# A change to a kernel

A Trainium2 kernel in raw Bass. Each change is traced through the code before it is run; then its result is given, and at the end why.

## The inputs

From the reference program:

~~~python
kernel_name = 'mk_conv_seq_d2_conv_nchw512_6b88d6'
~~~

The reference program's inputs, by name, type and shape:

~~~text
x: float32 [8, 512, 32, 32]
L0_conv_gn_weight: float32 [512]
L0_conv_gn_bias: float32 [512]
L0_conv_qkv_w: float32 [1536, 512]
L0_conv_qkv_b: float32 [1536]
L0_conv_out_w: float32 [512, 512]
L0_conv_out_b: float32 [512]
L1_conv_w_qkv: float32 [1536, 512, 1, 1]
L1_conv_w_dw: float32 [1536, 1, 5, 5]
L1_conv_w_pw: float32 [1536, 8, 1, 1]
L1_conv_w_proj: float32 [512, 1024, 1, 1]
~~~

## The kernel

This version passes the check below. Parts that the changes do not touch are left out, as marked.

~~~python
from contextlib import ExitStack
import numpy as np
import concourse.bass as bass
from concourse import mybir
P = 128
F32 = mybir.dt.float32
F32R = mybir.dt.float32r
ALU = mybir.AluOpType
ACT = mybir.ActivationFunctionType
AX_X = mybir.AxisListType.X
NB, C, H, W = 8, 512, 32, 32
L = H * W
CB = C // P
NHEAD, CH = 8, 64
PAIRS = NHEAD // 2
QB = L // P
GN_EPS = 1e-5
TAPS = 5
PAD = TAPS // 2
HP = H + 2 * PAD
DIM = 8
HEADS_SET = P // DIM
SETS = C // P
BLOCKS = 3 * SETS
ATT_EPS = 1e-15
HALF = 512
UNITS = NHEAD * QB
NW = P + HEADS_SET
FILL0 = 6
TAP_STEPS = TAPS * TAPS
CONV_STEPS = TAP_STEPS + 1
CHAIN = [1 if i < 3 else (0 if i % 2 else 1) for i in range(TAP_STEPS)]
CHUNK = [6, 5, 5, 5, 5]
def layer1_chunks():
    chunks = []
    for m in range(BLOCKS + 1):
        for r in range(len(CHUNK)):
            groups = []
            j, t = divmod(m, 3)
            if r == 0 and m > 0:
                groups += [("PW", m - 1, h) for h in range(2)]
            if r == 1 and m + 1 < BLOCKS:
                groups += [("P1", m + 1, h) for h in range(2)]
            if m < BLOCKS and t == 1:
                if r == 0:
                    groups += [("TK", j, h) for h in range(2)]
                if r == 2:
                    groups += [("TV", j, h) for h in range(2)]
                if r == 3:
                    groups += [("VK", 0, j)]
                if r == 4:
                    groups += [("NUM", 0, j, g) for g in range(3)]
            if m < BLOCKS and t == 2 and r == 1:
                groups += [("TB", 0, j, h) for h in range(2)]
            if t == 0 and m > 0:
                if r == 2:
                    groups += [("VK", 1, j - 1)]
                if r == 3:
                    groups += [("NUM", 1, j - 1, g) for g in range(3)]
                if r == 4:
                    groups += [("TB", 1, j - 1, h) for h in range(2)]
            lo = sum(CHUNK[:r])
            steps = [("CONV", m, i) for i in range(lo, lo + CHUNK[r])] if m < BLOCKS else []
            if groups or steps:
                chunks.append((groups, steps))
    return chunks
def timeline(l0, l1):
    chunks = layer1_chunks() if l1 else []
    total = len(chunks)
    done = [0]
    out = []
    def take(upto):
        part = ([], [])
        while done[0] < min(upto, total):
            g, s = chunks[done[0]]
            part[0].extend(g)
            part[1].extend(s)
            done[0] += 1
        return part
    if l1:
        out += [("P1", 0, 0), ("P1", 0, 1)]
    if l0:
        out += [("STATS",), ("MEAN",), ("VAR",)]
        first = [("V", i) for i in range(QB)] + [("QK", 0, t, h) for t in range(2) for h in range(2)]
        for i, step in enumerate(first):
            out.append(step)
            g, s = take((i + 1) * FILL0 // len(first))
            out += g + s
        out += [("S", 0), ("MAX", 0), ("EXP", 0)]
        for n in range(UNITS):
            g, s = take(FILL0 + -(-(n + 1) * (total - FILL0) // (UNITS - 1)))
            k = (len(s) + 1) // 2
            last_of_pair = n % (2 * QB) == 2 * QB - 1
            nxt = n + 1 < UNITS
            if nxt and last_of_pair:
                out += [("QK", (n + 1) // (2 * QB), t, h) for t in range(2) for h in range(2)]
            if n % 4 == 3:
                out.append(("RECIP", n // 4))
            if nxt:
                out += [("S", n + 1), ("MAX", n + 1)]
            out += s[:k] + g
            if nxt:
                out.append(("EXP", n + 1))
            if n % 4 == 0 and n > 0:
                out.append(("AV", n // 4 - 1))
            out.append(("T", n))
            out += s[k:]
        out.append(("AV", UNITS // 4 - 1))
    else:
        g, s = take(0)
    while done[0] < total:
        g, s = take(done[0] + 1)
        out += g + s
    if l1:
        out += [("PROJ", i) for i in range(2 * CB)]
    if l0:
        out += [("OUT", i) for i in range(2 * CB)]
    return out
GROUPS = ("P1", "MEAN", "VAR", "V", "QK", "PW", "TK", "TV", "VK", "NUM", "TB", "AV", "PROJ", "OUT")
def build(nc, x, w0qk, w0v, w0out, w1, wproj, pw, dw, gnw, gnb, qk_bias, v_bias, out_bias,
          identity, block_mask, head_mask, ones, out):
    STEPS = {f: timeline(*f) for f in ((True, False), (True, True), (False, True))}
    INDEX = {}
    for f, steps in STEPS.items():
        INDEX[f] = {s: i for i, s in enumerate([s for s in steps if s[0] in GROUPS])}
    G0, G1 = len(INDEX[True, False]), len(INDEX[False, True])
    assert len(INDEX[True, True]) == G0 + G1 and G0 % 2 == 0 and G1 % 2 == 0
    FIRST, BOTH, LAST = (True, False), (True, True), (False, True)
    ctx = ExitStack()
    with ctx:
        def sb(name, shape, dt=F32):
            return ctx.enter_context(nc.sbuf_tensor(name, shape, dt))
        def psum(name, shape):
            return ctx.enter_context(nc.psum_tensor(name, shape, F32))
        def sem(name):
            return ctx.enter_context(nc.semaphore(name))
        class Signal:
            def __init__(self, name, l0, l1, by=1):
                self.sem, self.l0, self.l1, self.by = sem(name), l0, l1, by
            def value(self, it, n):
                if isinstance(it, int):
                    k = self.l0 * min(it, NB) + self.l1 * max(it - 1, 0)
                    return (k + n) * self.by
                return it * ((self.l0 + self.l1) * self.by) + (n - self.l1) * self.by
        def positive(v):
            return not (isinstance(v, int) and v <= 0)
        w_small = sb("w_small", [P, CB, C])
# ... lines 148 to 166 left out
        probs = [sb(f"probs{i}", [P, L]) for i in range(2)]
        pt = sb("pt", [P, 2, QB, 2 * P])
        x1 = sb("x1", [P, CB, L])
# ... lines 170 to 190 left out
        gn_a = sb("gn_a", [P, CB])
        gn_nb = sb("gn_nb", [P, CB])
        wproj_sb = pt[:, :, :, :].rearrange("p a b c -> p (a b c)").rearrange("p (b n) -> p b n", b=2 * SETS)
        x_res = [probs[0][:, i * HALF:(i + 1) * HALF] for i in range(2)]
        y_out = [probs[1][:, i * HALF:(i + 1) * HALF] for i in range(2)]
        scores = [psum(f"scores{i}", [P, L]) for i in range(2)]
        pt_ps = psum("pt_ps", [P, QB, P])
        bank = [psum(f"bank{i}", [P, HALF]) for i in range(2)]
        const_in = sem("const_in")
        w0out_pre = sem("w0out_pre")
        setup_dve = sem("setup_dve")
        setup_pe = sem("setup_pe")
        x_in = Signal("x_in", 1, 0, 16)
        w0v_in = Signal("w0v_in", 1, 0, 16)
        w0qk_in = Signal("w0qk_in", PAIRS, 0, 16)
        w0out_in = Signal("w0out_in", 1, 0, 16)
        w1_in = Signal("w1_in", 0, SETS, 16)
        wproj_in = Signal("wproj_in", 0, 1, 16)
        x_res_in = [Signal(f"x_res_in{i}", CB, 0, 16) for i in range(2)]
        out_sent = [Signal(f"out_sent{i}", 0, CB, 16) for i in range(2)]
        product = Signal("product", G0, G1)
        emptied = [Signal(f"emptied{i}", G0 // 2, G1 // 2) for i in range(2)]
        scores_full = Signal("scores_full", UNITS, 0)
        max_done = Signal("max_done", UNITS, 0)
        bias_done = Signal("bias_done", UNITS, 0)
        exp_done = Signal("exp_done", UNITS, 0)
        pt_full = Signal("pt_full", UNITS, 0)
# ... lines 218 to 221 left out
        high_done = Signal("high_done", 4 * PAIRS, 0)
# ... lines 223 to 230 left out
        def products(f, it, step):
            return product.value(it, INDEX[f][step] + 1)
        def copies(f, it, *steps):
            last = {}
            for g in sorted(INDEX[f][s] for s in steps):
                last[g % 2] = g
            return [(b, emptied[b].value(it, g // 2 + 1)) for b, g in last.items()]
        block = ctx.enter_context(nc.Block())
        @block.sync
        def _(sp):
            for dst, src in ((pw_dense, pw), (dw_sb, dw), (gnw_sb, gnw), (gnb_sb, gnb), (qkb_sb, qk_bias),
                             (vb_sb, v_bias), (outb_sb, out_bias), (ident, identity), (bdmask, block_mask),
                             (hmask, head_mask), (mean_w, ones)):
                sp.dma_start(dst[:], src).then_inc(const_in, 16)
            def load_x(it):
                src = x[bass.ds(it, 1)] if not isinstance(it, int) else x[it:it + 1]
                sp.dma_start(u[:], src.rearrange("a (k p) t -> p (a k) t", p=P)).then_inc(x_in.sem, 16)
            def load_w0qk(j):
                sp.dma_start(w0qk_sb[:], w0qk[j]).then_inc(w0qk_in.sem, 16)
            def load_w1(j):
                sp.dma_start(w1_sb[:], w1[j]).then_inc(w1_in.sem, 16)
            load_x(0)
            sp.dma_start(w_small[:], w0v).then_inc(w0v_in.sem, 16)
            load_w0qk(0)
            load_w1(0)
            sp.dma_start(wproj_sb[:, 0:CB, :], w0out).then_inc(w0out_pre, 16)
            def iteration(it, f, more):
                l0, l1 = f
                if l0:
                    sp.wait_ge(product.sem, products(f, it, ("V", QB - 1)))
                    sp.dma_start(w_small[:], w0out).then_inc(w0out_in.sem, 16)
                for j in range(PAIRS):
                    if l0 and (j + 1 < PAIRS or more):
                        sp.wait_ge(product.sem, products(f, it, ("QK", j, 1, 1)))
                        load_w0qk((j + 1) % PAIRS)
                        if j + 1 == PAIRS:
                            load_x(it + 1)
                    if l1 and (j + 1 < SETS or l0):
                        sp.wait_ge(product.sem, products(f, it, ("P1", 3 * j + 2, 1)))
                        load_w1((j + 1) % SETS)
                if l1:
                    if l0:
                        sp.wait_ge(product.sem, products(f, it, ("AV", UNITS // 4 - 1)))
                    sp.dma_start(wproj_sb[:], wproj).then_inc(wproj_in.sem, 16)
                if l0:
                    for i in range(2 * CB):
                        if i < 2:
                            sp.wait_ge(pt_full.sem, pt_full.value(it, UNITS))
                        else:
                            for which, count in copies(f, it, ("OUT", i - 2)):
                                sp.wait_ge(emptied[which].sem, count)
                        ob, h = divmod(i, 2)
                        src = x[bass.ds(it, 1)] if not isinstance(it, int) else x[it:it + 1]
                        src = src[:, ob * P:(ob + 1) * P, h * HALF:(h + 1) * HALF]
                        sp.dma_start(x_res[i % 2], src.rearrange("a p t -> (a p) t"))\
                            .then_inc(x_res_in[i % 2].sem, 16)
                    if more:
                        sp.wait_ge(product.sem, products(f, it, ("OUT", 2 * CB - 1)))
                        sp.dma_start(w_small[:], w0v).then_inc(w0v_in.sem, 16)
            iteration(0, FIRST, True)
            with sp.Fori(1, NB - 1) as it:
                iteration(it, BOTH, True)
            iteration(NB - 1, BOTH, False)
            iteration(NB, LAST, False)
        @block.tensor
        def _(pe):
            mm = nc.tensor.matmul
            pe.wait_ge(const_in, 16 * 11)
            pe.wait_ge(w0out_pre, 16)
            for ob in range(CB):
                for j in range(PAIRS):
# ... lines 302 to 305 left out
            def group(it, f, step):
# ... lines 307 to 312 left out
                    pe.wait_ge(stats_done.sem, stats_done.value(it, 1 if kind == "MEAN" else 2))
                    rhs = mv[:, 0:1] if kind == "MEAN" else gn[:, 1:2]
                    last = mm(b[:, 0:1], mean_w[:], rhs, start=True, stop=True)
                elif kind == "V":
                    tb = step[1]
                    if tb == 0:
                        pe.wait_ge(u_ready.sem, u_ready.value(it, 1))
                        pe.wait_ge(w0v_in.sem, w0v_in.value(it, 1))
                    for k in range(CB):
                        last = mm(b[:], u[:, k, tb * P:(tb + 1) * P], w_small[:, k, :],
                                  start=(k == 0), stop=(k == CB - 1))
                elif kind == "QK":
                    _, j, t, h = step
                    if t == 0 and h == 0:
                        pe.wait_ge(w0qk_in.sem, w0qk_in.value(it, j + 1))
                    for k in range(CB):
                        last = mm(b[:], w0qk_sb[:, k, t, :], u[:, k, h * HALF:(h + 1) * HALF],
# ... lines 330 to 403 left out
                elif kind == "TB":
                    _, s, j, h = step
                    for which, count in copies(f, it, *[("NUM", s, j, g3) for g3 in ((0, 1) if h == 0 else (2,))]):
                        pe.wait_ge(emptied[which].sem, count)
                    for i in range(4):
                        last = nc.tensor.transpose(b[:, i * P:(i + 1) * P], num_t[:, 4 * h + i, :], ident[:])
                elif kind == "PROJ":
                    ob, h = divmod(step[1], 2)
                    if step[1] == 0:
                        pe.wait_ge(wproj_in.sem, wproj_in.value(it, 1))
                        for which, count in copies(f, it, *[("TB", s, j, hh) for s in range(2) for j in range(SETS) for hh in range(2)]):
                            pe.wait_ge(emptied[which].sem, count)
                    for k in range(2 * SETS):
                        last = mm(b[:], wproj_sb[:, k, ob * P:(ob + 1) * P], feat[:, k, h * HALF:(h + 1) * HALF],
                                  start=(k == 0), stop=(k == 2 * SETS - 1))
                last.then_inc(product.sem, 1)
            def iteration(it, f):
                for step in STEPS[f]:
                    if step[0] in GROUPS:
                        group(it, f, step)
                    elif step[0] == "S":
                        n = step[1]
                        j, qb, hd = n // (2 * QB), n // 2 % QB, n % 2
                        if positive(exp_done.value(it, n - 1)):
                            pe.wait_ge(exp_done.sem, exp_done.value(it, n - 1))
                        if n % (2 * QB) == 0:
                            for which, count in copies(f, it, *[("QK", j, t, h) for t in range(2) for h in range(2)]):
                                pe.wait_ge(emptied[which].sem, count)
                            pe.wait_ge(twice_done.sem, twice_done.value(it, 2 * j + 2))
                        for h in range(2):
                            for part in range(2):
                                last = mm(scores[hd][:, h * HALF:(h + 1) * HALF], q_st[:, hd, qb * P:(qb + 1) * P],
                                          k_st[:, hd, part, h * HALF:(h + 1) * HALF],
                                          start=(part == 0), stop=(part == 1))
                        last.then_inc(scores_full.sem, 1)
                    elif step[0] == "T":
                        n = step[1]
                        pe.wait_ge(exp_done.sem, exp_done.value(it, n + 1))
                        if positive(pt_copied.value(it, n)):
                            pe.wait_ge(pt_copied.sem, pt_copied.value(it, n))
                        for kb in range(QB):
                            last = nc.tensor.transpose(pt_ps[:, kb, :], probs[n % 2][:, kb * P:(kb + 1) * P], ident[:])
                        last.then_inc(pt_full.sem, 1)
            iteration(0, FIRST)
            with pe.Fori(1, NB) as it:
                iteration(it, BOTH)
            iteration(NB, LAST)
        @block.scalar
        def _(act):
            act.wait_ge(const_in, 16 * 11)
            def fn(dst, src, func, **kw):
                return nc.scalar.activation(dst, src, func, **kw)
            def iteration(it, f):
                for step in STEPS[f]:
                    kind = step[0]
                    g = INDEX[f].get(step)
                    if kind == "EXP":
                        n = step[1]
                        act.wait_ge(max_done.sem, max_done.value(it, n + 1))
                        fn(exp_bias[:, n % 4:n % 4 + 1], neg_max[:, n % 4:n % 4 + 1], ACT.Copy, scale=CH ** -0.5)\
                            .then_inc(bias_done.sem, 1)
                        act.wait_ge(bias_done.sem, bias_done.value(it, n + 1))
                        if n >= 2:
                            act.wait_ge(pt_full.sem, pt_full.value(it, n - 1))
                        fn(probs[n % 2][:], scores[n % 2][:], ACT.Exp, bias=exp_bias[:, n % 4:n % 4 + 1],
                           scale=CH ** -0.5, accum_out=row_sum[:, n % 16:n % 16 + 1]).then_inc(exp_done.sem, 1)
                    elif kind == "T":
                        n = step[1]
                        act.wait_ge(pt_full.sem, pt_full.value(it, n + 1))
                        fn(pt[:, n % 2, :, n // 2 % 2 * P:(n // 2 % 2 + 1) * P], pt_ps[:], ACT.Copy)\
                            .then_inc(pt_copied.sem, 1)
                    elif kind == "AV":
                        c = step[1]
                        act.wait_ge(inv_done.sem, inv_done.value(it, c + 1))
                        fn(inv_wide[:], inv_sum[:, c % 2, :].unsqueeze(2).broadcast_to((P, 4, CH)), ACT.Copy)\
                            .then_inc(wide_done.sem, 1)
                        act.wait_ge(product.sem, products(f, it, step))
                        if c > 0:
                            for which, count in copies(f, it, ("AV", c - 1)):
                                act.wait_ge(emptied[which].sem, count)
                        fn(inv_q[:], bank[g % 2][:, 2 * P:4 * P], ACT.Copy).then_inc(inv_q_done.sem, 1)
                    elif kind == "V":
                        act.wait_ge(product.sem, products(f, it, step))
                        tb = step[1]
                        fn(vy[:, 1:PAIRS + 1, tb * P:(tb + 1) * P],
# ... lines 489 to 534 left out
                        else:
                            last = fn(feat[:, SETS * step[1] + step[2], cols], src, ACT.Copy)
                        last.then_inc(emptied[g % 2].sem, 1)
                    elif kind == "PROJ":
                        i = step[1]
                        ob, h = divmod(i, 2)
                        for which, count in copies(f, it, step):
                            act.wait_ge(emptied[which].sem, count)
                        dst = out[bass.ds(it - 1, 1)] if not isinstance(it, int) else out[it - 1:it]
                        dst = dst[:, ob * P:(ob + 1) * P, h * HALF:(h + 1) * HALF]
                        act.dma_start(dst.rearrange("a p t -> (a p) t"), y_out[i % 2]).then_inc(out_sent[i % 2].sem, 16)
                        if i == 2 * CB - 1:
                            for s in out_sent:
                                act.wait_ge(s.sem, s.value(it, CB))
            iteration(0, FIRST)
            with act.Fori(1, NB) as it:
                iteration(it, BOTH)
            iteration(NB, LAST)
        @block.gpsimd
        def _(pool):
            pool.wait_ge(setup_dve, 1)
            with pool.Fori(0, NB) as it:
                pool.wait_ge(var_done.sem, it + 1)
                nc.gpsimd.tensor_tensor(gn[:, 3:4], gn[:, 4:5], gn[:, 5:6], ALU.pow).then_inc(std_done.sem, 1)
        @block.vector
        def _(dve):
# ... lines 561 to 574 left out
            def iteration(it, f):
                links = [0]
                def link(ins):
                    links[0] += 1
                    ins.then_inc(link_done.sem, 1)
                    dve.wait_ge(link_done.sem, link_done.value(it, links[0]))
                for step in STEPS[f]:
                    kind = step[0]
                    g = INDEX[f].get(step)
                    if kind == "MAX":
                        n = step[1]
                        dve.wait_ge(scores_full.sem, scores_full.value(it, n + 1))
                        v.tensor_reduce(neg_max[:, n % 4:n % 4 + 1], scores[n % 2][:], AX_X, ALU.max, negate=True)\
                            .then_inc(max_done.sem, 1)
# ... lines 589 to 613 left out
                                dve.wait_ge(product.sem, products(f, it, ("PW", m - 2, 1)))
# ... lines 615 to 629 left out
                    elif kind == "VAR":
# ... lines 631 to 638 left out
                        for k in range(CB):
# ... lines 640 to 642 left out
                            else:
                                link(v.tensor_scalar(u[:, k, :], u[:, k, :], gn_a[:, k:k + 1], gn_nb[:, k:k + 1],
                                                     ALU.mult, ALU.subtract))
                        v.tensor_copy(gn[:, 0:1], bank[g % 2][:, 0:1]).then_inc(emptied[g % 2].sem, 1)
                        v.tensor_copy(mv[:, 0:1], gn_a[:, 0:1]).then_inc(u_ready.sem, 1)
                    elif kind == "QK":
                        _, j, t, h = step
                        dve.wait_ge(high_done.sem, high_done.value(it, 4 * j + 2 * t + h + 1))
                        cols = slice(h * HALF, (h + 1) * HALF)
                        for hd in range(2):
                            high = (q_st[0:CH, hd, cols] if t == 0 else k_st[0:CH, hd, 0, cols]).bitcast(F32)
# ... lines 654 to 687 left out
                    elif kind == "PROJ":
                        i = step[1]
                        ob, h = divmod(i, 2)
                        dve.wait_ge(product.sem, products(f, it, step))
                        if i >= 2:
                            dve.wait_ge(out_sent[i % 2].sem, out_sent[i % 2].value(it, i // 2))
                        v.tensor_tensor(y_out[i % 2], bank[g % 2][:], x1[:, ob, h * HALF:(h + 1) * HALF], ALU.add)\
                            .then_inc(emptied[g % 2].sem, 1)
                    elif kind == "OUT":
                        i = step[1]
                        ob, h = divmod(i, 2)
                        dve.wait_ge(product.sem, products(f, it, step))
                        dve.wait_ge(x_res_in[i % 2].sem, x_res_in[i % 2].value(it, i // 2 + 1))
                        v.scalar_tensor_tensor(x1[:, ob, h * HALF:(h + 1) * HALF], bank[g % 2][:], outb2[:, ob:ob + 1],
                                               x_res[i % 2], ALU.add, ALU.add).then_inc(emptied[g % 2].sem, 1)
                assert links[0] == (LINKS0 if f[0] else 0) + (LINKS1 if f[1] else 0), links
            iteration(0, FIRST)
            with dve.Fori(1, NB) as it:
                iteration(it, BOTH)
            iteration(NB, LAST)
def kernel(x, L0_conv_gn_weight, L0_conv_gn_bias, L0_conv_qkv_w, L0_conv_qkv_b, L0_conv_out_w, L0_conv_out_b,
           L1_conv_w_qkv, L1_conv_w_dw, L1_conv_w_pw, L1_conv_w_proj):
    import concourse.bacc as bacc
    from concourse.bass_utils import run_bass_kernel_spmd
    def lay(a):
        return np.ascontiguousarray(a)
    def per_block(a):
        return lay(np.asarray(a).reshape(-1, P).T)
    x, qkv_w, qkv_b = np.asarray(x), np.asarray(L0_conv_qkv_w), np.asarray(L0_conv_qkv_b)
    w_t = qkv_w.T.reshape(CB, P, 3, PAIRS, P)
    order = np.arange(3 * C).reshape(SETS, HEADS_SET, 3, DIM).transpose(0, 2, 1, 3).reshape(-1)
    w1 = np.asarray(L1_conv_w_qkv).reshape(3 * C, C)[order].reshape(SETS, 3, P, CB, P)
    bias = qkv_b[:2 * C].reshape(2, NHEAD, CH).transpose(2, 1, 0)
    arrays = {
        "x": lay(x.reshape(NB, C, L)),
        "w0qk": lay(w_t[:, :, 0:2].transpose(3, 1, 0, 2, 4)),
        "w0v": lay(w_t[:, :, 2].reshape(CB, P, C).transpose(1, 0, 2)),
        "w0out": lay(np.asarray(L0_conv_out_w).T.reshape(CB, P, C).transpose(1, 0, 2)),
        "w1": lay(w1.transpose(0, 4, 3, 1, 2)),
        "wproj": lay(np.asarray(L1_conv_w_proj).reshape(C, 2 * C).T.reshape(2 * SETS, P, C).transpose(1, 0, 2)),
        "pw": lay(np.asarray(L1_conv_w_pw).reshape(3 * C, DIM)[order].reshape(BLOCKS, HEADS_SET, DIM, DIM)
                  .transpose(1, 3, 0, 2).reshape(P, BLOCKS, DIM)),
        "dw": lay(np.asarray(L1_conv_w_dw).reshape(3 * C, TAPS * TAPS)[order].reshape(BLOCKS, P, -1)
                  .transpose(1, 0, 2)),
        "gnw": per_block(L0_conv_gn_weight),
        "gnb": per_block(L0_conv_gn_bias),
        "qk_bias": lay(np.concatenate([bias, bias], 0)),
        "v_bias": per_block(qkv_b[2 * C:]),
        "out_bias": per_block(L0_conv_out_b),
        "identity": np.eye(P, dtype=np.float32),
        "block_mask": np.kron(np.eye(HEADS_SET), np.ones((DIM, DIM))).astype(np.float32),
        "head_mask": np.kron(np.eye(HEADS_SET), np.ones((DIM, 1))).astype(np.float32),
        "ones": np.full((P, P), 1.0 / P, np.float32),
    }
    nc = bacc.Bacc("TRN2", target_bir_lowering=False, num_devices=1, dynamic_dma_scratch_size=1024)
    args = {n: nc.dram_tensor(f"in_{n}", a.shape, F32, kind="ExternalInput").ap() for n, a in arrays.items()}
    out = nc.dram_tensor("out_0", (NB, C, L), F32, kind="ExternalOutput").ap()
    build(nc, out=out, **args)
    r = run_bass_kernel_spmd(nc, [{f"in_{n}": a for n, a in arrays.items()}], core_ids=[0])
    return r.results[0]["out_0"].reshape(NB, C, H, W)
~~~

## The check

Each version is built for the chip and then run in the instruction-level simulator with its race detector on. The run must end, and the outputs must be finite and agree with the reference within bounds. A version can fail by a data race, a semaphore race, a deadlock, NaN or inf, wrong values, a read of memory that it has not written, or a refusal by the build. The simulator fills memory that was never written with NaN and refuses most reads of bytes that still belong to an earlier tile. The race detector takes semaphore waits and drains, with what follows from them, as order. Queue order serves between TensorE's matmuls and transposes, except in the row-tile case below; on another engine it does not order a compute instruction's write after an earlier compute instruction's read, whatever the distance. It also counts as data races, when nothing orders them, two engines on one PSUM bank and 32-partition quadrant, reads included; two matmuls from different row tiles of one tiling mode into one bank and quadrant; and two Pool instructions in which different Q7 cores both read or both write the same 16 partitions, the cores being counted from each operand's start partition. A wait on an engine's compute instruction covers its earlier compute instructions. Most reads of SBUF or PSUM bytes last written under another tensor's name are refused, padding included.

## Change 1, to the kernel above

~~~diff
--- before.py
+++ after.py
@@ -26,7 +26,7 @@
 HALF = 512
 UNITS = NHEAD * QB
 NW = P + HEADS_SET
-FILL0 = 6
+FILL_FIRST, FILL_LAST = 20, 5
 TAP_STEPS = TAPS * TAPS
 CONV_STEPS = TAP_STEPS + 1
 CHAIN = [1 if i < 3 else (0 if i % 2 else 1) for i in range(TAP_STEPS)]
@@ -34,98 +34,121 @@
 def layer1_chunks():
     chunks = []
     for m in range(BLOCKS + 1):
-        for r in range(len(CHUNK)):
-            groups = []
-            j, t = divmod(m, 3)
-            if r == 0 and m > 0:
-                groups += [("PW", m - 1, h) for h in range(2)]
-            if r == 1 and m + 1 < BLOCKS:
-                groups += [("P1", m + 1, h) for h in range(2)]
-            if m < BLOCKS and t == 1:
-                if r == 0:
-                    groups += [("TK", j, h) for h in range(2)]
-                if r == 2:
-                    groups += [("TV", j, h) for h in range(2)]
-                if r == 3:
-                    groups += [("VK", 0, j)]
-                if r == 4:
-                    groups += [("NUM", 0, j, g) for g in range(3)]
-            if m < BLOCKS and t == 2 and r == 1:
-                groups += [("TB", 0, j, h) for h in range(2)]
-            if t == 0 and m > 0:
-                if r == 2:
-                    groups += [("VK", 1, j - 1)]
-                if r == 3:
-                    groups += [("NUM", 1, j - 1, g) for g in range(3)]
-                if r == 4:
-                    groups += [("TB", 1, j - 1, h) for h in range(2)]
+        j, t = divmod(m, 3)
+        window = [[] for _ in CHUNK]
+        if t != 2 and m < BLOCKS:
+            window[1].append(("P1", m + 1, 0))
+            window[3].append(("P1", m + 1, 1))
+        if t == 1:
+            window[0] += [("PW", m - 1, 0), ("PW", m - 1, 1), ("TK", j, 0)]
+            window[1] += [("TK", j, 1)]
+            if m > 1:
+                window[2] += [("TB", 1, j - 1, h) for h in range(2)]
+            window[4] += [("TV", j, 0), ("TV", j, 1)]
+        if t == 2:
+            window[0] += [("VK", 0, j)]
+            window[1] += [("NUM", 0, j, 0), ("NUM", 0, j, 1)]
+            window[2] += [("NUM", 0, j, 2), ("PW", m - 1, 0)]
+            window[3] += [("PW", m - 1, 1)]
+            if m + 1 < BLOCKS:
+                window[2].insert(1, ("P1", m + 1, 0))
+                window[3].insert(0, ("P1", m + 1, 1))
+            window[4] += [("TB", 0, j, h) for h in range(2)]
+        if t == 0 and m > 0:
+            last = m == BLOCKS
+            window[0] += [("PW", m - 1, 0), ("PW", m - 1, 1)]
+            window[2] += [("VK", 1, j - 1)]
+            window[3] += [("NUM", 1, j - 1, 0)]
+            window[4] += [("NUM", 1, j - 1, 1), ("NUM", 1, j - 1, 2)]
+            if last:
+                window[4] += [("TB", 1, j - 1, h) for h in range(2)]
+        for r, groups in enumerate(window):
             lo = sum(CHUNK[:r])
             steps = [("CONV", m, i) for i in range(lo, lo + CHUNK[r])] if m < BLOCKS else []
             if groups or steps:
                 chunks.append((groups, steps))
     return chunks
-def timeline(l0, l1):
+GROUPS = ("P1", "MEAN", "VAR", "V", "QK", "PW", "TK", "TV", "VK", "NUM", "TB", "AV", "PROJ", "OUT")
+BY_VECTOR = ("VK", "NUM", "PROJ", "OUT")
+def timeline(l0, l1, l2):
     chunks = layer1_chunks() if l1 else []
-    total = len(chunks)
-    done = [0]
-    out = []
+    done, out = [0], []
+    def add(groups, steps):
+        steps, late = list(steps), []
+        per = -(-len(steps) // max(1, len(groups)))
+        for g in groups:
+            out.append(g)
+            part, steps = steps[:per], steps[per:]
+            out.extend(part[:1])
+            out.extend(late)
+            late = [("COPY", g)] if g[0] in BY_VECTOR else []
+            out.extend(part[1:])
+        out.extend(steps[:1] + late + steps[1:])
     def take(upto):
-        part = ([], [])
-        while done[0] < min(upto, total):
-            g, s = chunks[done[0]]
-            part[0].extend(g)
-            part[1].extend(s)
+        groups, steps = [], []
+        while done[0] < min(upto, len(chunks)):
+            groups += chunks[done[0]][0]
+            steps += chunks[done[0]][1]
             done[0] += 1
-        return part
+        return groups, steps
     if l1:
         out += [("P1", 0, 0), ("P1", 0, 1)]
     if l0:
-        out += [("STATS",), ("MEAN",), ("VAR",)]
-        first = [("V", i) for i in range(QB)] + [("QK", 0, t, h) for t in range(2) for h in range(2)]
-        for i, step in enumerate(first):
-            out.append(step)
-            g, s = take((i + 1) * FILL0 // len(first))
-            out += g + s
+        out.append(("STATS",))
+    first = [("PROJ", i) for i in range(2 * CB)] if l2 else []
+    if l0:
+        first.insert(min(1, len(first)), ("MEAN",))
+        first.insert(min(3, len(first)), ("VAR",))
+        first += [("V", i) for i in range(QB)] + [("QK", 0, t, h) for t in (1, 0) for h in range(2)]
+    for i, step in enumerate(first):
+        g, s = take((i + 1) * FILL_FIRST // len(first))
+        add([step] + g, s)
+    if l0:
         out += [("S", 0), ("MAX", 0), ("EXP", 0)]
+        rest = len(chunks) - done[0] - FILL_LAST
+        begun = done[0]
         for n in range(UNITS):
-            g, s = take(FILL0 + -(-(n + 1) * (total - FILL0) // (UNITS - 1)))
-            k = (len(s) + 1) // 2
-            last_of_pair = n % (2 * QB) == 2 * QB - 1
+            g, s = take(begun + (n + 1) * rest // UNITS if l1 else 0)
             nxt = n + 1 < UNITS
-            if nxt and last_of_pair:
-                out += [("QK", (n + 1) // (2 * QB), t, h) for t in range(2) for h in range(2)]
+            if nxt and n % (2 * QB) == 2 * QB - 1:
+                out += [("QK", (n + 1) // (2 * QB), t, h) for t in (1, 0) for h in range(2)]
+            if nxt:
+                out.append(("S", n + 1))
+            k = len(s) // 2
+            add(g[:len(g) // 2], s[:k])
+            if nxt:
+                out.append(("MAX", n + 1))
+            add(g[len(g) // 2:], s[k:-1])
             if n % 4 == 3:
-                out.append(("RECIP", n // 4))
-            if nxt:
-                out += [("S", n + 1), ("MAX", n + 1)]
-            out += s[:k] + g
+                out += [("RECIP", n // 4), ("WIDE", n // 4)]
+            if n % 4 == 0 and n > 0:
+                out.append(("AV", n // 4 - 1))
             if nxt:
                 out.append(("EXP", n + 1))
+            out += s[-1:] if k or s else []
             if n % 4 == 0 and n > 0:
-                out.append(("AV", n // 4 - 1))
+                out.append(("COPY", ("AV", n // 4 - 1)))
             out.append(("T", n))
-            out += s[k:]
-        out.append(("AV", UNITS // 4 - 1))
-    else:
-        g, s = take(0)
-    while done[0] < total:
+        out += [("AV", UNITS // 4 - 1), ("COPY", ("AV", UNITS // 4 - 1))]
+        for i in range(2 * CB):
+            g, s = take(done[0] + 1 if i % 2 else 0)
+            add([("OUT", i)] + g, s)
+    while done[0] < len(chunks):
         g, s = take(done[0] + 1)
-        out += g + s
-    if l1:
-        out += [("PROJ", i) for i in range(2 * CB)]
-    if l0:
-        out += [("OUT", i) for i in range(2 * CB)]
+        add(g, s)
     return out
-GROUPS = ("P1", "MEAN", "VAR", "V", "QK", "PW", "TK", "TV", "VK", "NUM", "TB", "AV", "PROJ", "OUT")
 def build(nc, x, w0qk, w0v, w0out, w1, wproj, pw, dw, gnw, gnb, qk_bias, v_bias, out_bias,
           identity, block_mask, head_mask, ones, out):
-    STEPS = {f: timeline(*f) for f in ((True, False), (True, True), (False, True))}
+    FLAGS = [(True, False, False), (True, True, False), (True, True, True), (False, True, True), (False, False, True)]
+    BEGIN, SECOND, STEADY, DRAIN, END = FLAGS
+    STEPS = {f: timeline(*f) for f in FLAGS}
     INDEX = {}
     for f, steps in STEPS.items():
         INDEX[f] = {s: i for i, s in enumerate([s for s in steps if s[0] in GROUPS])}
-    G0, G1 = len(INDEX[True, False]), len(INDEX[False, True])
-    assert len(INDEX[True, True]) == G0 + G1 and G0 % 2 == 0 and G1 % 2 == 0
-    FIRST, BOTH, LAST = (True, False), (True, True), (False, True)
+    G0, G2 = len(INDEX[BEGIN]), len(INDEX[END])
+    G1 = len(INDEX[SECOND]) - G0
+    assert len(INDEX[STEADY]) == G0 + G1 + G2 and G0 % 2 == 0 and G1 % 2 == 0 and G2 % 2 == 0
+    x1_dram = nc.dram_tensor("x1_dram", (NB, C, L), F32, kind="Internal").ap()
     ctx = ExitStack()
     with ctx:
         def sb(name, shape, dt=F32):
@@ -135,13 +158,13 @@
         def sem(name):
             return ctx.enter_context(nc.semaphore(name))
         class Signal:
-            def __init__(self, name, l0, l1, by=1):
-                self.sem, self.l0, self.l1, self.by = sem(name), l0, l1, by
+            def __init__(self, name, l0, l1, l2=0, by=1):
+                self.sem, self.l0, self.l1, self.l2, self.by = sem(name), l0, l1, l2, by
             def value(self, it, n):
                 if isinstance(it, int):
-                    k = self.l0 * min(it, NB) + self.l1 * max(it - 1, 0)
+                    k = self.l0 * min(it, NB) + self.l1 * min(max(it - 1, 0), NB) + self.l2 * max(it - 2, 0)
                     return (k + n) * self.by
-                return it * ((self.l0 + self.l1) * self.by) + (n - self.l1) * self.by
+                return it * ((self.l0 + self.l1 + self.l2) * self.by) + (n - self.l1 - 2 * self.l2) * self.by
         def positive(v):
             return not (isinstance(v, int) and v <= 0)
         w_small = sb("w_small", [P, CB, C])
@@ -191,7 +214,7 @@
         gn_a = sb("gn_a", [P, CB])
         gn_nb = sb("gn_nb", [P, CB])
         wproj_sb = pt[:, :, :, :].rearrange("p a b c -> p (a b c)").rearrange("p (b n) -> p b n", b=2 * SETS)
-        x_res = [probs[0][:, i * HALF:(i + 1) * HALF] for i in range(2)]
+        res = [probs[0][:, i * HALF:(i + 1) * HALF] for i in range(2)]
         y_out = [probs[1][:, i * HALF:(i + 1) * HALF] for i in range(2)]
         scores = [psum(f"scores{i}", [P, L]) for i in range(2)]
         pt_ps = psum("pt_ps", [P, QB, P])
@@ -200,16 +223,17 @@
         w0out_pre = sem("w0out_pre")
         setup_dve = sem("setup_dve")
         setup_pe = sem("setup_pe")
-        x_in = Signal("x_in", 1, 0, 16)
-        w0v_in = Signal("w0v_in", 1, 0, 16)
-        w0qk_in = Signal("w0qk_in", PAIRS, 0, 16)
-        w0out_in = Signal("w0out_in", 1, 0, 16)
-        w1_in = Signal("w1_in", 0, SETS, 16)
-        wproj_in = Signal("wproj_in", 0, 1, 16)
-        x_res_in = [Signal(f"x_res_in{i}", CB, 0, 16) for i in range(2)]
-        out_sent = [Signal(f"out_sent{i}", 0, CB, 16) for i in range(2)]
-        product = Signal("product", G0, G1)
-        emptied = [Signal(f"emptied{i}", G0 // 2, G1 // 2) for i in range(2)]
+        x_in = Signal("x_in", 1, 0, 0, 16)
+        w0v_in = Signal("w0v_in", 1, 0, 0, 16)
+        w0qk_in = Signal("w0qk_in", PAIRS, 0, 0, 16)
+        w0out_in = Signal("w0out_in", 1, 0, 0, 16)
+        w1_in = Signal("w1_in", 0, SETS, 0, 16)
+        wproj_in = Signal("wproj_in", 0, 1, 0, 16)
+        res_in = [Signal(f"res_in{i}", CB, 0, CB, 16) for i in range(2)]
+        x1_sent = Signal("x1_sent", 1, 0, 0, 16)
+        out_sent = [Signal(f"out_sent{i}", 0, 0, CB, 16) for i in range(2)]
+        product = Signal("product", G0, G1, G2)
+        emptied = [Signal(f"emptied{i}", G0 // 2, G1 // 2, G2 // 2) for i in range(2)]
         scores_full = Signal("scores_full", UNITS, 0)
         max_done = Signal("max_done", UNITS, 0)
         bias_done = Signal("bias_done", UNITS, 0)
@@ -254,44 +278,61 @@
             load_w0qk(0)
             load_w1(0)
             sp.dma_start(wproj_sb[:, 0:CB, :], w0out).then_inc(w0out_pre, 16)
+            def image(t, i):
+                return t[i:i + 1] if isinstance(i, int) else t[bass.ds(i, 1)]
+            def load_res(it, f, src, kind, i):
+                if i >= 2:
+                    for which, count in copies(f, it, (kind, i - 2)):
+                        sp.wait_ge(emptied[which].sem, count)
+                ob, h = divmod(i, 2)
+                src = src[:, ob * P:(ob + 1) * P, h * HALF:(h + 1) * HALF]
+                sp.dma_start(res[i % 2], src.rearrange("a p t -> (a p) t")).then_inc(res_in[i % 2].sem, 16)
             def iteration(it, f, more):
-                l0, l1 = f
+                l0, l1, l2 = f
+                last_image = it - 2 if isinstance(it, int) else sp.snap(it - 2)
+                if l2:
+                    if not l0:
+                        sp.wait_ge(product.sem, product.value(it, 0))
+                    sp.wait_ge(x1_sent.sem, x1_sent.value(it - 1, 0))
+                    for i in range(2 * CB):
+                        load_res(it, f, image(x1_dram, last_image), "PROJ", i)
+                loads = []
                 if l0:
-                    sp.wait_ge(product.sem, products(f, it, ("V", QB - 1)))
-                    sp.dma_start(w_small[:], w0out).then_inc(w0out_in.sem, 16)
-                for j in range(PAIRS):
-                    if l0 and (j + 1 < PAIRS or more):
-                        sp.wait_ge(product.sem, products(f, it, ("QK", j, 1, 1)))
-                        load_w0qk((j + 1) % PAIRS)
-                        if j + 1 == PAIRS:
+                    loads.append((("V", QB - 1), "w0out", 0))
+                    loads += [(("QK", j, 0, 1), "w0qk", j + 1) for j in range(PAIRS) if j + 1 < PAIRS or more]
+                if l1:
+                    loads += [(("P1", 3 * j + 2, 1), "w1", j + 1) for j in range(SETS) if j + 1 < SETS or l0]
+                for user, what, j in sorted(loads, key=lambda load: INDEX[f][load[0]]):
+                    sp.wait_ge(product.sem, products(f, it, user))
+                    if what == "w0out":
+                        sp.dma_start(w_small[:], w0out).then_inc(w0out_in.sem, 16)
+                    elif what == "w1":
+                        load_w1(j % SETS)
+                    else:
+                        load_w0qk(j % PAIRS)
+                        if j == PAIRS:
                             load_x(it + 1)
-                    if l1 and (j + 1 < SETS or l0):
-                        sp.wait_ge(product.sem, products(f, it, ("P1", 3 * j + 2, 1)))
-                        load_w1((j + 1) % SETS)
                 if l1:
                     if l0:
                         sp.wait_ge(product.sem, products(f, it, ("AV", UNITS // 4 - 1)))
+                    elif l2:
+                        sp.wait_ge(product.sem, products(f, it, ("PROJ", 2 * CB - 1)))
                     sp.dma_start(wproj_sb[:], wproj).then_inc(wproj_in.sem, 16)
                 if l0:
+                    sp.wait_ge(pt_full.sem, pt_full.value(it, UNITS))
                     for i in range(2 * CB):
-                        if i < 2:
-                            sp.wait_ge(pt_full.sem, pt_full.value(it, UNITS))
-                        else:
-                            for which, count in copies(f, it, ("OUT", i - 2)):
-                                sp.wait_ge(emptied[which].sem, count)
-                        ob, h = divmod(i, 2)
-                        src = x[bass.ds(it, 1)] if not isinstance(it, int) else x[it:it + 1]
-                        src = src[:, ob * P:(ob + 1) * P, h * HALF:(h + 1) * HALF]
-                        sp.dma_start(x_res[i % 2], src.rearrange("a p t -> (a p) t"))\
-                            .then_inc(x_res_in[i % 2].sem, 16)
+                        load_res(it, f, image(x, it), "OUT", i)
                     if more:
-                        sp.wait_ge(product.sem, products(f, it, ("OUT", 2 * CB - 1)))
+                        for which, count in copies(f, it, ("OUT", 2 * CB - 1)):
+                            sp.wait_ge(emptied[which].sem, count)
                         sp.dma_start(w_small[:], w0v).then_inc(w0v_in.sem, 16)
-            iteration(0, FIRST, True)
-            with sp.Fori(1, NB - 1) as it:
-                iteration(it, BOTH, True)
-            iteration(NB - 1, BOTH, False)
-            iteration(NB, LAST, False)
+            iteration(0, BEGIN, True)
+            iteration(1, SECOND, True)
+            with sp.Fori(2, NB - 1) as it:
+                iteration(it, STEADY, True)
+            iteration(NB - 1, STEADY, False)
+            iteration(NB, DRAIN, False)
+            iteration(NB + 1, END, False)
         @block.tensor
         def _(pe):
             mm = nc.tensor.matmul
@@ -323,7 +364,7 @@
                                   start=(k == 0), stop=(k == CB - 1))
                 elif kind == "QK":
                     _, j, t, h = step
-                    if t == 0 and h == 0:
+                    if t == 1 and h == 0:
                         pe.wait_ge(w0qk_in.sem, w0qk_in.value(it, j + 1))
                     for k in range(CB):
                         last = mm(b[:], w0qk_sb[:, k, t, :], u[:, k, h * HALF:(h + 1) * HALF],
@@ -411,8 +452,9 @@
                     ob, h = divmod(step[1], 2)
                     if step[1] == 0:
                         pe.wait_ge(wproj_in.sem, wproj_in.value(it, 1))
-                        for which, count in copies(f, it, *[("TB", s, j, hh) for s in range(2) for j in range(SETS) for hh in range(2)]):
-                            pe.wait_ge(emptied[which].sem, count)
+                        if not f[1]:
+                            for i in range(2):
+                                pe.wait_ge(emptied[i].sem, emptied[i].value(it, 0))
                     for k in range(2 * SETS):
                         last = mm(b[:], wproj_sb[:, k, ob * P:(ob + 1) * P], feat[:, k, h * HALF:(h + 1) * HALF],
                                   start=(k == 0), stop=(k == 2 * SETS - 1))
@@ -444,10 +486,12 @@
                         for kb in range(QB):
                             last = nc.tensor.transpose(pt_ps[:, kb, :], probs[n % 2][:, kb * P:(kb + 1) * P], ident[:])
                         last.then_inc(pt_full.sem, 1)
-            iteration(0, FIRST)
-            with pe.Fori(1, NB) as it:
-                iteration(it, BOTH)
-            iteration(NB, LAST)
+            iteration(0, BEGIN)
+            iteration(1, SECOND)
+            with pe.Fori(2, NB) as it:
+                iteration(it, STEADY)
+            iteration(NB, DRAIN)
+            iteration(NB + 1, END)
         @block.scalar
         def _(act):
             act.wait_ge(const_in, 16 * 11)
@@ -463,6 +507,9 @@
                         fn(exp_bias[:, n % 4:n % 4 + 1], neg_max[:, n % 4:n % 4 + 1], ACT.Copy, scale=CH ** -0.5)\
                             .then_inc(bias_done.sem, 1)
                         act.wait_ge(bias_done.sem, bias_done.value(it, n + 1))
+                        if n == 1 and f[2]:
+                            for sent in out_sent:
+                                act.wait_ge(sent.sem, sent.value(it, CB))
                         if n >= 2:
                             act.wait_ge(pt_full.sem, pt_full.value(it, n - 1))
                         fn(probs[n % 2][:], scores[n % 2][:], ACT.Exp, bias=exp_bias[:, n % 4:n % 4 + 1],
@@ -472,11 +519,13 @@
                         act.wait_ge(pt_full.sem, pt_full.value(it, n + 1))
                         fn(pt[:, n % 2, :, n // 2 % 2 * P:(n // 2 % 2 + 1) * P], pt_ps[:], ACT.Copy)\
                             .then_inc(pt_copied.sem, 1)
-                    elif kind == "AV":
+                    elif kind == "WIDE":
                         c = step[1]
                         act.wait_ge(inv_done.sem, inv_done.value(it, c + 1))
                         fn(inv_wide[:], inv_sum[:, c % 2, :].unsqueeze(2).broadcast_to((P, 4, CH)), ACT.Copy)\
                             .then_inc(wide_done.sem, 1)
+                    elif kind == "AV":
+                        c = step[1]
                         act.wait_ge(product.sem, products(f, it, step))
                         if c > 0:
                             for which, count in copies(f, it, ("AV", c - 1)):
@@ -535,21 +584,28 @@
                         else:
                             last = fn(feat[:, SETS * step[1] + step[2], cols], src, ACT.Copy)
                         last.then_inc(emptied[g % 2].sem, 1)
-                    elif kind == "PROJ":
-                        i = step[1]
+                    elif step[0] == "COPY" and step[1][0] == "PROJ":
+                        i = step[1][1]
                         ob, h = divmod(i, 2)
-                        for which, count in copies(f, it, step):
+                        for which, count in copies(f, it, step[1]):
                             act.wait_ge(emptied[which].sem, count)
-                        dst = out[bass.ds(it - 1, 1)] if not isinstance(it, int) else out[it - 1:it]
+                        dst = out[bass.ds(it - 2, 1)] if not isinstance(it, int) else out[it - 2:it - 1]
                         dst = dst[:, ob * P:(ob + 1) * P, h * HALF:(h + 1) * HALF]
                         act.dma_start(dst.rearrange("a p t -> (a p) t"), y_out[i % 2]).then_inc(out_sent[i % 2].sem, 16)
-                        if i == 2 * CB - 1:
-                            for s in out_sent:
-                                act.wait_ge(s.sem, s.value(it, CB))
-            iteration(0, FIRST)
-            with act.Fori(1, NB) as it:
-                iteration(it, BOTH)
-            iteration(NB, LAST)
+                    elif step == ("COPY", ("OUT", 2 * CB - 1)):
+                        for which, count in copies(f, it, ("OUT", 2 * CB - 2), ("OUT", 2 * CB - 1)):
+                            act.wait_ge(emptied[which].sem, count)
+                        dst = x1_dram[bass.ds(it, 1)] if not isinstance(it, int) else x1_dram[it:it + 1]
+                        act.dma_start(dst.rearrange("a (k p) t -> p (a k) t", p=P), x1[:]).then_inc(x1_sent.sem, 16)
+                if not f[0] and f[2]:
+                    for sent in out_sent:
+                        act.wait_ge(sent.sem, sent.value(it, CB))
+            iteration(0, BEGIN)
+            iteration(1, SECOND)
+            with act.Fori(2, NB) as it:
+                iteration(it, STEADY)
+            iteration(NB, DRAIN)
+            iteration(NB + 1, END)
         @block.gpsimd
         def _(pool):
             pool.wait_ge(setup_dve, 1)
@@ -579,6 +635,10 @@
                     ins.then_inc(link_done.sem, 1)
                     dve.wait_ge(link_done.sem, link_done.value(it, links[0]))
                 for step in STEPS[f]:
+                    if step[0] in BY_VECTOR or step[0] == "AV":
+                        continue
+                    if step[0] == "COPY":
+                        step = step[1]
                     kind = step[0]
                     g = INDEX[f].get(step)
                     if kind == "MAX":
@@ -647,7 +707,7 @@
                         v.tensor_copy(mv[:, 0:1], gn_a[:, 0:1]).then_inc(u_ready.sem, 1)
                     elif kind == "QK":
                         _, j, t, h = step
-                        dve.wait_ge(high_done.sem, high_done.value(it, 4 * j + 2 * t + h + 1))
+                        dve.wait_ge(high_done.sem, high_done.value(it, 4 * j + 2 * (1 - t) + h + 1))
                         cols = slice(h * HALF, (h + 1) * HALF)
                         for hd in range(2):
                             high = (q_st[0:CH, hd, cols] if t == 0 else k_st[0:CH, hd, 0, cols]).bitcast(F32)
@@ -691,20 +751,26 @@
                         dve.wait_ge(product.sem, products(f, it, step))
                         if i >= 2:
                             dve.wait_ge(out_sent[i % 2].sem, out_sent[i % 2].value(it, i // 2))
-                        v.tensor_tensor(y_out[i % 2], bank[g % 2][:], x1[:, ob, h * HALF:(h + 1) * HALF], ALU.add)\
+                        dve.wait_ge(res_in[i % 2].sem, res_in[i % 2].value(it, i // 2 + 1))
+                        v.tensor_tensor(y_out[i % 2], bank[g % 2][:], res[i % 2], ALU.add)\
                             .then_inc(emptied[g % 2].sem, 1)
                     elif kind == "OUT":
                         i = step[1]
                         ob, h = divmod(i, 2)
                         dve.wait_ge(product.sem, products(f, it, step))
-                        dve.wait_ge(x_res_in[i % 2].sem, x_res_in[i % 2].value(it, i // 2 + 1))
+                        before = CB if f[2] else 0
+                        dve.wait_ge(res_in[i % 2].sem, res_in[i % 2].value(it, before + i // 2 + 1))
+                        if i == 0 and f[1]:
+                            dve.wait_ge(x1_sent.sem, x1_sent.value(it, 0))
                         v.scalar_tensor_tensor(x1[:, ob, h * HALF:(h + 1) * HALF], bank[g % 2][:], outb2[:, ob:ob + 1],
-                                               x_res[i % 2], ALU.add, ALU.add).then_inc(emptied[g % 2].sem, 1)
+                                               res[i % 2], ALU.add, ALU.add).then_inc(emptied[g % 2].sem, 1)
                 assert links[0] == (LINKS0 if f[0] else 0) + (LINKS1 if f[1] else 0), links
-            iteration(0, FIRST)
-            with dve.Fori(1, NB) as it:
-                iteration(it, BOTH)
-            iteration(NB, LAST)
+            iteration(0, BEGIN)
+            iteration(1, SECOND)
+            with dve.Fori(2, NB) as it:
+                iteration(it, STEADY)
+            iteration(NB, DRAIN)
+            iteration(NB + 1, END)
 def kernel(x, L0_conv_gn_weight, L0_conv_gn_bias, L0_conv_qkv_w, L0_conv_qkv_b, L0_conv_out_w, L0_conv_out_b,
            L1_conv_w_qkv, L1_conv_w_dw, L1_conv_w_pw, L1_conv_w_proj):
     import concourse.bacc as bacc
~~~

### Trace

1. The diff, in order.
- `FILL0` becomes `FILL_FIRST, FILL_LAST = 20, 5`; `layer1_chunks` redistributes the groups over windows.
- `timeline(l0, l1, l2)` gains a third stage: `PROJ` of image `it - 2` moves to the head of an iteration. `COPY` and `WIDE` steps appear, and `QK` runs t=1 before t=0.
- Five flag sets BEGIN, SECOND, STEADY, DRAIN, END; counts G0, G1, G2; a DRAM tensor `x1_dram`.
- `Signal` gains `l2`; `res_in`, `x1_sent`, `out_sent`, `product` and `emptied` get new counts. `wproj_in = Signal("wproj_in", 0, 1, 0, 16)`.
- Sync: `load_res` for PROJ and OUT into `probs[0]`, weight loads sorted by use, `wproj` loaded after the last AV (or the last PROJ), `w0v` after the OUT copies.
- TensorE: QK waits at t=1; PROJ waits `emptied` only if `not f[1]`; the `wproj_in` wait line is context and stays.
- ScalarE: an `out_sent` wait at n=1, WIDE split from AV, the out store for `it - 2`, the x1 store.
- VectorE: `BY_VECTOR` and AV steps are skipped and done at COPY; PROJ adds `res`; OUT waits `x1_sent`.

2. `Signal.value`. For an integer `it`, `k = l0*min(it,NB) + l1*min(max(it-1,0),NB) + l2*max(it-2,0)`. For layer 1 alone, iterations 1..it-1 have run before `it`, which gives it-1; for l2, iterations 2..it-1 give it-2. The loop form is `it*(sum) + (n - l1 - 2*l2)`, and at it=2 with l0=l1=l2=1 it gives 6-3 = 3 = 2+1+0. The two forms agree.

3. BEGIN's timeline: `first` is empty, MEAN goes in at 0 and VAR at min(3,1)=1, then V and QK follow. With l2 the order is PROJ0, MEAN, PROJ1, VAR, PROJ2 and so on. Every step in BY_VECTOR obtains a COPY through `add`, and AV gets its own. With no steps `per` is 0 and the COPY is emitted at the end by `late`. In the unit loop the pieces `s[:k]`, `s[k:-1]` and `s[-1:]` cover all of s, including len 1 (k=0, the last piece). No step is lost.

4. QK order. Is `high_done` still matched? VectorE waits `4*j + 2*(1 - t) + h + 1`: t=1 gives 1, 2 and t=0 gives 3, 4, the timeline's order. The `w0qk_in` wait sits at t=1, h=0, the first use, and the reload waits on `("QK", j, 0, 1)`, the last use. This place agrees.

5. Iteration 0, OUT. Sync waits `pt_full.value(0, UNITS)`, so every transpose that read `probs` is finished, then fills `res`. VectorE waits `res_in` with before=0. Could the next EXP(0) overwrite `probs[0]` while OUT still reads it? ScalarE waits `max_done`, incremented by a VectorE instruction after the OUT ones, and a wait on an engine's compute instruction covers its earlier compute instructions. The reads are behind that wait.

6. x1. ScalarE waits `emptied` for the last two OUT copies, then sends x1 to `x1_dram` with +16. In iteration 1 OUT 0 waits `x1_sent.value(1, 0)` = 16 before rewriting x1. In iteration 2 Sync waits `x1_sent.value(1, 0)` = 16 before reading image 0. Image 0 was stored in iteration 0, so that wait can be met and is sufficient.

7. `wproj`. In which iterations does its semaphore rise? The only increment is `sp.dma_start(wproj_sb[:], wproj).then_inc(wproj_in.sem, 16)` under `if l1`, once each in iterations 1 to 8. The startup transfer into the same bytes increments `w0out_pre` instead. In iteration 1 (SECOND) the load follows `products(f, it, ("AV", UNITS // 4 - 1))`, which SECOND does reach as it holds no PROJ. After iteration 1 the semaphore is 16.

8. The consumer. PROJ now runs in an l2 iteration, first at it=2. TensorE executes `pe.wait_ge(wproj_in.sem, wproj_in.value(it, 1))` when `step[1] == 0`. By the loop form: 2*(0+1+0)*16 + (1-1-0)*16 = 32. By the integer form: (1*min(1,8) + 1)*16 = 32. The data needed is already there at 16, yet the wait asks for 32.

9. Can the second +16 arrive while TensorE stands there? Sync's iteration 2 with STEADY first does the PROJ `res` loads. The third of them waits on `copies(f, it, ("PROJ", 0))`, the VectorE copy of PROJ 0, which needs the PROJ 0 product. TensorE has not issued PROJ 0, so Sync stops at i=2. Even apart from that, the wproj load of iteration 2 is behind the wait for the last AV of iteration 2, which TensorE issues after PROJ in its queue. PROJ 0 therefore waits for a load that waits for PROJ 0.

10. Could another path raise the count? Lines of `group` and `iteration` are left out, but both the wait and the count are printed, and the load is on the Sync queue, printed whole from its block on. Nothing else in the printed code names `wproj_in`. Before the change PROJ was in the same l1 iteration as its load, so `value(it, 1)` was right; moving PROJ one iteration later leaves the target one load high. At END (it=9) the target would be 9*16 = 144 against 8 loads, 128, so the mismatch persists.

11. Remaining places. Is there something met before iteration 2? SECOND's wproj write into `pt` waits on the product of the last AV, and TensorE's earlier AV reads and transposes lie before it; the ScalarE writes of `pt` precede AV. The `w0v` reload waits `emptied` of the last OUT, so `w_small` is no longer being read. `feat` in PROJ with f[1] true has no printed wait of its own; whether the bank wait at the head of `group` (partly left out: group) or another left-out wait covers the TB copies is open, and `feat` is read only from PROJ 0 on, behind the wait that never passes.

12. Weighing. The unmet wait is certain on every schedule: TensorE sits at 32 in iteration 2 while the semaphore holds 16, Sync stops at its third residual load, ScalarE and VectorE wait for products. Nothing printed in iterations 0 and 1 shows an earlier race or a build refusal. The forecast is a hang.

Verdict before the run: it deadlocks (chance of passing: 3 in 100).

### Result

The version deadlocked.

~~~text
DeadlockException: Deadlock detected!
simulate(): machine quiescent with 38 timeline(s) still parked — deadlock:
  Core 0: DVE waits for PE, PE waits for SP, SP waits for ACT, ACT waits for DVE.
  The program has branches, so an instruction said to be still to come may never run.
  Core 0: DVE is stuck at I-15014 (FusedRegOps, just before kernel.py:755): p
~~~

## Trying a fix

Steps 7 to 9 found it: DVE's stop before line 755 is PROJ's copy, and PE waits for SP at `wproj_in`, 32 against 16. SP's link to ACT is likely the shared `emptied`. The target must count earlier iterations' loads; two further PROJ order gaps are also mended.

~~~diff
--- before.py
+++ after.py
@@ -102,5 +102,5 @@
         first += [("V", i) for i in range(QB)] + [("QK", 0, t, h) for t in (1, 0) for h in range(2)]
     for i, step in enumerate(first):
-        g, s = take((i + 1) * FILL_FIRST // len(first))
+        g, s = take((i + 1) * FILL_FIRST // len(first) if l0 else i + 1)
         add([step] + g, s)
     if l0:
@@ -452,5 +452,5 @@
                     ob, h = divmod(step[1], 2)
                     if step[1] == 0:
-                        pe.wait_ge(wproj_in.sem, wproj_in.value(it, 1))
+                        pe.wait_ge(wproj_in.sem, wproj_in.value(it, 0))
                         if not f[1]:
                             for i in range(2):
@@ -750,5 +750,5 @@
                         ob, h = divmod(i, 2)
                         dve.wait_ge(product.sem, products(f, it, step))
-                        if i >= 2:
+                        if i >= 2 or not f[0]:
                             dve.wait_ge(out_sent[i % 2].sem, out_sent[i % 2].value(it, i // 2))
                         dve.wait_ge(res_in[i % 2].sem, res_in[i % 2].value(it, i // 2 + 1))
~~~

`value(it, 0)` gives 16 at iteration 2 and 128 at END, matching the loads. In DRAIN, 15 chunks by PROJ 5 put TB (0, 0) ahead of PROJ 6, so `feat` would change early; one chunk per PROJ keeps all eight first. END's first two `y_out` writes now wait for DRAIN's last stores, 448. Left-out waits and code never yet run for `l2` remain the risk, so passing is likelier than not. Chance of passing: 69 in 100.

The patched version passed the check.

The run confirms that the three hunks together pass; it tested none alone, and the patched version was not run on a chip. The target line cures the deadlock. The `feat` and `y_out` hunks follow from printed lines but are not proven. In DRAIN the `out_sent` waits of PROJ 0 and 1 add nothing, since ScalarE's wait at n=1 already ordered them. One chunk per PROJ gives up part of DRAIN's planned interleaving.

## Why change 1 failed

The rule comes from the code: a wait passes only if the increments it counts can happen before the waiter goes on. Before the change PROJ shared the iteration with its weight load, and Sync issued that load without needing any PROJ of that iteration, so a target that counted the current iteration's load was right.

By the code's waits a chip would hang as well; not run.

The trace in hindsight. The forecast was right. Step 8 decided it, and step 9 showed the second load unreachable.

Step 12 is false for ScalarE in "ScalarE and VectorE wait for products": the message has "ACT waits for DVE", which fits ScalarE's `COPY` of PROJ waiting on `emptied`, while a product comes from TensorE. Step 3 is false, for several groups, in "the COPY is emitted at the end by `late`": `out.extend(late)` emits an earlier group's COPY right after the next group.

Step 9's link from Sync to VectorE's copy follows the code, though the message says "SP waits for ACT". Step 11 doubts `feat` only at PROJ 0; it did not follow DRAIN's timeline to the TB steps placed before PROJ 6. Its doubt about the wait at the head of `group` rests on left-out lines, and the patched version's pass does not isolate it.

To carry over. When a consumer moves to another iteration, recompute every wait target it keeps, unchanged context lines included, at its first trip, and check that the increment it asks for does not need the consumer to pass that wait.
